# Start-up and early-chunk schedule of the scan layer: four row tiles normalised up front, larger hidden-state overflow buffer, deeper look-ahead, and stores moved between DMA queues

A Trainium2 kernel in raw Bass for eight cores, reviewed for correctness before it was run.

## The reference

~~~python
import numpy as np
import jax
import jax.numpy as jnp
def _softmax(x, axis=-1):
    return jax.nn.softmax(x, axis=axis)
def _gelu(x):
    return jax.nn.gelu(x, approximate=True)
def _silu(x):
    return jax.nn.silu(x)
def _sigmoid(x):
    return jax.nn.sigmoid(x)
def _layernorm(x, axis=-1, eps=1e-5):
    m = jnp.mean(x, axis=axis, keepdims=True)
    v = jnp.var(x, axis=axis, keepdims=True)
    return (x - m) / jnp.sqrt(v + eps)
def _scatter_add(tgt, idx, src, axis=0):
    return tgt.at[idx].add(src)
def _segment_sum(src, seg, n):
    return jax.ops.segment_sum(src, seg, n)
kernel_name = 'mk_sandwich_d1_jaxref_2048_ee11a4'
def setup_inputs(seed: int = 0):
    np.random.seed(seed)
    _w = jnp.asarray
    def _L0_attn_setup():
        import jax, jax.numpy as jnp
        import numpy as np
        B, T, C = (4, 4096, 2048)
        def _scan_op(a, bb):
            g_i, v_i = a
            g_j, v_j = bb
            return (g_j * g_i, g_j * v_i + v_j)
        key = jax.random.key(seed)
        k1, k2 = jax.random.split(key)
        x = jax.random.normal(k1, (B, T, C), dtype=jnp.float32)
        W = jax.random.normal(k2, (2 * C, C), dtype=jnp.float32) * (1.0 / np.sqrt(C))
        b = jnp.zeros((2 * C,), dtype=jnp.float32)
        return {'x': x, 'W': W, 'b': b}
    _L0_attn_in = _L0_attn_setup()
    def _L0_ffn_setup():
        import jax, jax.numpy as jnp
        import numpy as np
        B, S, D, H = (8, 4096, 2048, 5120)
        def ternarize_weight(w):
            abs_mean = jnp.maximum(jnp.mean(jnp.abs(w)), 1e-05)
            thr = 0.7 * abs_mean
            one = jnp.ones((), dtype=w.dtype)
            q = jnp.where(w > thr, one, jnp.where(w < -thr, -one, jnp.zeros((), dtype=w.dtype)))
            return w + jax.lax.stop_gradient(q * abs_mean - w)
        key = jax.random.key(seed)
        k1, k2, k3 = jax.random.split(key, 3)
        x = jax.random.normal(k1, (B, S, D), dtype=jnp.float32)
        w_fc = jax.random.normal(k2, (H, D), dtype=jnp.float32) / np.sqrt(D).astype(np.float32)
        w_proj = jax.random.normal(k3, (D, H), dtype=jnp.float32) / np.sqrt(H).astype(np.float32)
        return {'x': x, 'w_fc': w_fc, 'w_proj': w_proj}
    _L0_ffn_in = _L0_ffn_setup()
    _d = {
        "L0_attn_x": _L0_attn_in["x"],
        "L0_attn_W": _L0_attn_in["W"],
        "L0_attn_b": _L0_attn_in["b"],
        "L0_ffn_w_fc": _L0_ffn_in["w_fc"],
        "L0_ffn_w_proj": _L0_ffn_in["w_proj"],
    }
    _x0 = _d["L0_attn_x"]
    _d["L0_attn_x"] = jax.random.normal(jax.random.fold_in(jax.random.key(seed), 1), (16, 2048, 2048), dtype=_x0.dtype)
    del _x0
    return _d
def reference(L0_attn_x, L0_attn_W, L0_attn_b, L0_ffn_w_fc, L0_ffn_w_proj):
    def _L0_attn_ref(x, W, b):
        import jax, jax.numpy as jnp
        import numpy as np
        B, T, C = (4, 4096, 2048)
        def _scan_op(a, bb):
            g_i, v_i = a
            g_j, v_j = bb
            return (g_j * g_i, g_j * v_i + v_j)
        params = jnp.einsum('btc,dc->btd', x, W) + b
        gates, values = jnp.split(params, 2, axis=-1)
        gates = jax.nn.sigmoid(gates)
        values = jnp.tanh(values)
        _, hidden = jax.lax.associative_scan(_scan_op, (gates, values), axis=1)
        return hidden
    def _L0_ffn_ref(x, w_fc, w_proj):
        import jax, jax.numpy as jnp
        import numpy as np
        B, S, D, H = (8, 4096, 2048, 5120)
        def ternarize_weight(w):
            abs_mean = jnp.maximum(jnp.mean(jnp.abs(w)), 1e-05)
            thr = 0.7 * abs_mean
            one = jnp.ones((), dtype=w.dtype)
            q = jnp.where(w > thr, one, jnp.where(w < -thr, -one, jnp.zeros((), dtype=w.dtype)))
            return w + jax.lax.stop_gradient(q * abs_mean - w)
        h = jnp.einsum('bsd,hd->bsh', x, ternarize_weight(w_fc))
        h = jnp.square(jax.nn.relu(h))
        return jnp.einsum('bsh,dh->bsd', h, ternarize_weight(w_proj))
    x = L0_attn_x
    x = x + _layernorm(_L0_attn_ref(_layernorm(x, axis=-1), L0_attn_W, L0_attn_b), axis=-1)
    x = x + _layernorm(_L0_ffn_ref(_layernorm(x, axis=-1), L0_ffn_w_fc, L0_ffn_w_proj), axis=-1)
    return x
~~~

## The kernel before

This version passed the check below.

Parts that the change does not touch are left out, as marked.

~~~python
import contextlib
import numpy as np
import concourse.bass as bass
import concourse.mybir as mybir
from concourse.bass_utils import run_bass_kernel_spmd
F32 = mybir.dt.float32
BF16 = mybir.dt.bfloat16
FP8 = mybir.dt.float8e4
AF = mybir.ActivationFunctionType
ALU = mybir.AluOpType
AX = mybir.AxisListType
T, C, D, H = 4096, 2048, 4096, 5120
SEQ = 2048
EPS = 1e-5
P = 128
KC = C // P
NP = C // P
CHA = 256
NA = T // CHA
TA = CHA // P
CHF = 512
NF = T // CHF
TF = CHF // P
HT = H // P
NCB = C // 512
HG = 2
NW = 5
NST = 4
NPC = 5
HH = HT // 2
NS = 14
NZ = 7
QDT = FP8
class Line:
    def __init__(self, sem):
        self.sem, self.n, self.todo, self.seen = sem, 0, [], {}
    def wait(self, *marks):
        for m in marks:
            if m is None:
                continue
            if isinstance(m, list):
                self.wait(*m)
                continue
            sem, v = m
            if self.seen.get(sem.name, 0) >= v:
                continue
            self.seen[sem.name] = v
            self.todo.append(lambda e, sem=sem, v=v: e.wait_ge(sem, v))
    def do(self, f, *marks):
        self.wait(*marks)
        self.n += 1
        sem = self.sem
        self.todo.append(lambda e: f(e).then_inc(sem, 1))
        return (sem, self.n)
    def quiet(self, f, *marks):
        self.wait(*marks)
        self.todo.append(f)
    def dma(self, slot, f, *marks):
        self.wait(*marks)
        slot.n += 16
        sem, n = slot.sem, slot.n
        self.todo.append(lambda e: f(e).then_inc(sem, 16))
        return (sem, n)
    def play(self, e):
        for f in self.todo:
            f(e)
class Slot:
    def __init__(self, sem):
        self.sem, self.n = sem, 0
class op:
# ... lines 71 to 112 left out
def build_program():
    nc = bass.Bass("TRN2", target_bir_lowering=False)
    x_d = nc.dram_tensor("x", [T // P, P, C], F32, kind="ExternalInput").ap()
    w_d = nc.dram_tensor("W", [NP, 2, 2, P, 8 * P], F32, kind="ExternalInput").ap()
    bT_d = nc.dram_tensor("bT", [P, D // P], F32, kind="ExternalInput").ap()
    wfc_d = nc.dram_tensor("wfc", [HT, 2, P, 8 * P], F32, kind="ExternalInput").ap()
    wpj_d = nc.dram_tensor("wpj", [2, HH, 2, P, 2 * 512], F32, kind="ExternalInput").ap()
    id32_d = nc.dram_tensor("id32", [P, P], F32, kind="ExternalInput").ap()
    out_d = nc.dram_tensor("out", [T // P, P, C], F32, kind="ExternalOutput").ap()
    x1_d = nc.dram_tensor("x1_s", [T // P, P, C], F32).ap()
    qfc_d = nc.dram_tensor("qfc_s", [HT, P, KC * P], QDT).ap()
    xh_d = nc.dram_tensor("xh_s", [T // P, P, C], BF16).ap()
    w7_d = nc.dram_tensor("w7_s", [7, P, 2, HH, 512], QDT).ap()
    h_d = nc.dram_tensor("h_s", [T // P, P, HT * P], BF16).ap()
    est = contextlib.ExitStack()
    sem = lambda n: est.enter_context(nc.semaphore(n))
    slots = lambda n, k: [Slot(sem(f"{n}{i}")) for i in range(k)]
    with est:
        PE, DVE, ACT, POOL, SP = (Line(sem("s_" + n)) for n in ("pe", "dve", "act", "pool", "sp"))
        def sb(stack, n, s, d):
            return stack.enter_context(nc.sbuf_tensor(n, s, d))
# ... lines 134 to 144 left out
        sm = columns("sm", ("mv1", "mv2", "mv3", "mv4"), 2)
        s1 = columns("s1", ("ve1", "rs1", "nm1", "ve2", "rs2", "ve3", "rs3", "nm3", "ve4", "rs4", "sc4", "bs4"), 1)
        nm2 = sb(est, "nm2", [P, T // P], F32)
        cm = contextlib.ExitStack()
        xin = sb(cm, "xin", [P, C], F32)
        xn = sb(cm, "xn", [P, C], BF16)
        slab = [sb(cm, f"slab{i}", [P, 1024], F32) for i in range(3)]
        xr = sb(cm, "xr", [P, C], F32)
        qst = [sb(cm, f"qst{i}", [P, 1024], QDT) for i in range(3)]
        xn3 = sb(cm, "xn3", [P, C], BF16)
        cm.close()
        cp = contextlib.ExitStack()
        xb = [sb(cp, f"xb{i}", [P, C // 2], F32) for i in range(2)]
        y = [sb(cp, f"y{i}", [P, C], F32) for i in range(2)]
        hs1 = sb(cp, "hs1", [P, HH, P], BF16)
        pc_b = [sb(cp, f"pc{i}", [P, HH, P], BF16) for i in range(3, NPC)]
        cp.close()
        cw = contextlib.ExitStack()
        sb(cw, "gap0", [P, 12 * 1024], FP8)
        xr2 = sb(cw, "xr2", [P, C], F32)
        sb(cw, "gap1", [P, 12 * 1024], FP8)
        NX = 4
        hTx = sb(cw, "hTx", [P, NX, CHA], F32)
        cw.close()
        cf = contextlib.ExitStack()
        wx1 = sb(cf, "wx1", [P, 4, 3, 1024], QDT)
        sb(cf, "gap2", [P, 12 * 1024], FP8)
        hst_b = [sb(cf, f"hst_b{i}", [P, TF, HG, P], BF16) for i in range(NST)]
        wx2 = sb(cf, "wx2", [P, 1, 3, 1024], QDT)
        cf.close()
        sb(est, "below", [P, 39 * 1024], FP8)
        psA = [est.enter_context(nc.psum_tensor(f"psA{i}", [P, 512], F32)) for i in range(4)]
        psB = est.enter_context(nc.psum_tensor("psB", [P, 2048], F32))
        bankA = [t[:, :] for t in psA]
        bankB = [psB[:, i * 512:(i + 1) * 512] for i in range(4)]
        ra = contextlib.ExitStack()
        wt = sb(ra, "wt", [P, NP, 2, KC * P], BF16)
        xnT = [sb(ra, f"xnT{i}", [P, KC, CHA], BF16) for i in range(2)]
        gt = [sb(ra, f"gt{i}", [P, CHA], F32) for i in range(2)]
        NHT = 21
        hTr = sb(ra, "hTr", [P, NHT, CHA], F32)
        ra.close()
        rs = contextlib.ExitStack()
        sb(rs, "gap5", [P, 146 * 1024], FP8)
        xs = sb(rs, "xs", [P, C], F32)
        rs.close()
        rf = contextlib.ExitStack()
        xn1T0 = sb(rf, "xn1T0", [P, KC, CHF], BF16)
        zb = [sb(rf, f"zb{i}", [P, CHF], F32) for i in range(NZ)]
        wq = sb(rf, "wq", [P, HT, KC * P], QDT)
        xn1T1 = sb(rf, "xn1T1", [P, KC, CHF], BF16)
        q4 = [sb(rf, f"q4_{i}", [P, 4, 512], QDT) for i in range(2)]
        q5 = [sb(rf, f"q5_{i}", [P, 5, 512], QDT) for i in range(2)]
        tx = sb(rf, "tx", [P, KC // 2, CHF // 2], BF16)
        wx0 = sb(rf, "wx0", [P, 9, 3, 1024], QDT)
        rf.close()
        xn1T = [xn1T0, xn1T1]
        wx = [t[:, g] for t, n in ((wx0, 9), (wx1, 4), (wx2, 1)) for g in range(n)]
        rh = contextlib.ExitStack()
        sb(rh, "gap3", [P, 126 * 1024], FP8)
        hst_a = [sb(rh, f"hst_a{i}", [P, TF, HG, P], BF16) for i in range(NST)]
        rh.close()
# ... lines 207 to 209 left out
        w7 = {}
        w7_half = lambda m, c: w7.__setitem__((m, c), sb(rp, f"w7_{m}{c}", [P, HH, 512], QDT))
        w7_half(6, 1)
        for m in (3, 4, 1, 2):
            w7_half(m, 0)
            w7_half(m, 1)
        w7_half(6, 0)
        sb(rp, "gap4", [P, 6 * 1024], FP8)
        for m in (5, 7):
            w7_half(m, 0)
            w7_half(m, 1)
        rp.close()
        hsum = [hs0, hs1]
        d_c = slots("d_c", 1)[0]
        d_xh = slots("d_xh", 1)[0]
        d_w = slots("d_slab", NW)
        d_xin = slots("d_xin", 1)[0]
        d_tr = slots("d_tr", 2)
        d_xr = slots("d_xr", 2)
        d_xb = slots("d_xb", 2)
        d_st = slots("d_st", 2)
        d_q7 = slots("d_q7", 2)
        d_q = slots("d_q", 3)
        d_wq = slots("d_wq", 10)
        d_wp = slots("d_wp", 7)
        d_hs = slots("d_hs", NST)
        d_pc = slots("d_pc", NPC)
        SP.dma(d_c, op.dma_start(out=bT[:, :], in_=bT_d[:, :]))
        t_const = SP.dma(d_c, op.dma_start(out=id32[:, :], in_=id32_d[:, :]))
        t_half = DVE.do(op.memset(mhalf[:, :], -0.5))
        ring = {"at": 0, "of": 4}
# ... lines 241 to 250 left out
        xn1T_free = [None, None]
        free = {"xin": None, "xn": None, "nm1": None, "rs1": None, "rs2": None,
                "xn3": None, "nm3": None, "mv1": None, "mv3": None, "xr": None, "rs4": None, "sc4": None, "bs4": None}
        def scaling(n, st, src, t_in):
            mv, ve, rs, nm = sm[f"mv{n}"], s1[f"ve{n}"], s1[f"rs{n}"], s1[f"nm{n}"]
            for j in range(4):
                t = DVE.do(op.bn_stats(st[:, 6 * j:6 * j + 6], src[:, 512 * j:512 * j + 512]), t_in)
            t = DVE.do(op.bn_aggr(mv, st[:, :]), t, free[f"mv{n}"])
            DVE.do(op.tensor_scalar(out=ve, in0=mv[:, 1:2], scalar1=EPS, scalar2=None, op0=ALU.add), t)
            t = DVE.do(op.tensor_scalar(out=mv[:, 0:1], in0=mv[:, 0:1], scalar1=-1.0, scalar2=None, op0=ALU.mult), t)
            t = POOL.do(op.tensor_tensor(out=rs, in0=ve, in1=mhalf[:, :], op=ALU.pow), t, t_half, free[f"nm{n}"])
            t = POOL.do(op.tensor_tensor(out=nm, in0=mv[:, 0:1], in1=rs, op=ALU.mult), t)
            free[f"mv{n}"] = t
            return t
        def ln_stats(src, t_in):
            return scaling(1, st1, src, t_in)
        def ln_norm(src, t, out=None):
            free["nm1"] = t = ACT.do(op.activation(
                out=(xn if out is None else out)[:, :], in_=src[:, :], func=AF.Identity,
                bias=s1["nm1"], scale=s1["rs1"]), t, free["xn"] if out is None else None)
            return t
        def ln_transpose(n, t, src=None):
            k, tt = divmod(n, TA)
            t = SP.dma(d_tr[k % 2] if src is None else d_xb[1], op.dma_start(
                out=xnT[k % 2][:, :, tt * P:(tt + 1) * P], in_=(xn if src is None else src)[:, :], transpose=True),
                t, xnT_free[k % 2])
            if src is None:
                free["xn"] = t
            xnT_mark[k].append(t)
            return t
        def ln_load(n):
            return SP.dma(d_xin, op.dma_start(out=xin[:, :], in_=x_d[n]), free["xin"])
        def rows():
            t_in = ln_load(TA)
            yield
            for n in range(TA, T // P):
                t = ln_stats(xin, t_in)
                yield
                t = ln_norm(xin, t)
                free["xin"] = t
                yield
                if n + 1 < T // P:
                    t_in = ln_load(n + 1)
                yield
                ln_transpose(n, t)
                yield
        xh_mark = {}
        def x3_load(q, tiles=range(TF)):
            for tt in tiles:
                n = q * TF + tt
                xn1T_mark[q].append(SP.dma(d_tr[q % 2], op.dma_start(
                    out=xn1T[q % 2][:, :, tt * P:(tt + 1) * P], in_=xh_d[n], transpose=True),
                    xh_mark[n], xn1T_free[q % 2]))
        qfc_mark = {}
        stage = [s[:, :] for s in slab] + [xr[:, 0:1024], xr[:, 1024:2048]]
        slab_free = [None] * NW
        q_free = [None] * 3
        nslab = [0]
        def slab_load(src, n=3):
            i = nslab[0] % n
            nslab[0] += 1
            t = SP.dma(d_w[i], op.dma_start(out=stage[i], in_=src), slab_free[i])
            return i, t
        acc_free, acc_end = [None], [None]
        phase = [""]
        half = [False]
        def abs_pass(srcs):
            phase[0] = "abs"
            ahead = []
            for n in range(len(srcs)):
                while len(ahead) < min(3, len(srcs) - n):
                    ahead.append(slab_load(srcs[n + len(ahead)]))
                i, t = ahead.pop(0)
                acc_end[0] = slab_free[i] = ACT.do(op.activation(out=stage[i], in_=stage[i], func=AF.Abs,
                                                    accum_out=acc[:, n:n + 1]), t, acc_free[0])
                yield
        def tern_pass(srcs, thr, dst, marks):
            phase[0] = "tern"
            ahead = []
            def lower(n, i, t):
                return ACT.do(op.activation(out=qst[n % 3][:, :], in_=stage[i], func=AF.Sign, scale=1.0 - 2.0 ** -24,
                                            bias=thr, saturate=False), t, q_free[n % 3])
            def store(n, t):
                q_free[n % 3] = marks[n] = SP.dma(d_q[n % 3], op.dma_start(out=dst(n), in_=qst[n % 3][:, :]), t)
            done = None
            for n in range(len(srcs)):
                while len(ahead) < min(3, len(srcs) - n):
                    ahead.append(slab_load(srcs[n + len(ahead)]))
                i, t = ahead.pop(0)
                k = n % 3
                t = lower(n, i, t)
                if done is not None:
                    store(n - 1, done)
                half[0] = True
                yield
                half[0] = False
                slab_free[i] = done = DVE.do(op.scalar_tensor_tensor(
                    out=qst[k][:, :], in0=stage[i], scalar=thr, in1=qst[k][:, :],
                    op0=ALU.is_gt, op1=ALU.min, saturate=False), t)
                yield
            store(len(srcs) - 1, done)
        def mean_abs(n, am, thr, nthr):
            t = DVE.do(op.tensor_reduce(out=amc["red"][:, :], in_=acc[:, 0:n], axis=AX.X, op=ALU.add),
                       acc_end[0])
            acc_free[0] = t
            ones = stage[0][:, 0:P]
            t = DVE.do(op.memset(ones, 1.0), slab_free[0])
            yield
            yield
            yield
            key, bank = next_bank()
            slab_free[0] = t = PE.do(op.matmul(bank[:, 0:1], ones, amc["red"][:, :], start=True, stop=True),
                                     t, bank_free[key])
            yield
            t = DVE.do(op.tensor_scalar(out=amc[am][:, :], in0=bank[:, 0:1], scalar1=1.0 / (H * C),
                                        scalar2=EPS, op0=ALU.mult, op1=ALU.max), t)
# ... lines 367 to 369 left out
            t = DVE.do(op.tensor_scalar(out=amc[nthr][:, :], in0=amc[thr][:, :], scalar1=-1.0,
                                        scalar2=None, op0=ALU.mult), t)
            DVE.wait(t)
            ACT.wait(t)
        def prep_fc():
            fcs = [wfc_d[ht, k] for ht in range(HT) for k in range(2)]
            yield from abs_pass(fcs)
            yield from mean_abs(80, "am_fc", "thr_fc", "nthr_fc")
            yield from tern_pass(fcs, amc["thr_fc"][:, :],
                                 lambda n: qfc_d[n // 2][:, (n % 2) * 1024:(n % 2 + 1) * 1024], qfc_mark)
        q7_free = [[], []]
        q7_done = []
        def prep_pj(start):
# ... lines 383 to 385 left out
            t = DVE.do(op.tensor_scalar(out=amc["amsq_pj"][:, :], in0=amc["am_pj"][:, :],
                                        scalar1=amc["am_pj"][:, :], scalar2=None, op0=ALU.mult))
            DVE.wait(t, start)
            ACT.wait(start)
            phase[0] = "tern"
            ahead = []
            def q4_half(n):
                return q4[(n // 2) % 2][:, 2 * (n % 2):2 * (n % 2) + 2, :].rearrange("p a n -> p (a n)")
            def lower(n, i, t):
                return ACT.do(op.activation(out=q4_half(n), in_=stage[i], func=AF.Sign, scale=1.0 - 2.0 ** -24,
                                            bias=amc["thr_pj"][:, :], saturate=False), t, *q7_free[(n // 2) % 2])
# ... lines 397 to 403 left out
            for n in range(len(pjs)):
# ... lines 405 to 428 left out
                if ahead:
                    low = lower(n + 1, *ahead[0])
                yield
            store(2 * HH - 1, done)
            q7_done.extend(q7_free[0] + q7_free[1])
        w_mark = {}
        w_todo = [(j, r, k) for j in range(NP) for r in range(2) for k in range(2)]
        w_ahead = []
        def w_prefetch(n, depth):
# ... lines 438 to 440 left out
        def w_load():
            for n, (j, r, k) in enumerate(w_todo):
                w_prefetch(n, NW)
                i, t = w_ahead.pop(0)
                dst = wt[:, j, r, k * 1024:(k + 1) * 1024]
                if r == 0:
                    t = DVE.do(op.tensor_copy(out=dst, in_=stage[i]), t)
                else:
                    t = ACT.do(op.copy(out=dst, in_=stage[i]), t)
                slab_free[i] = t
                w_mark[j, r, k] = t
                if k == 1:
                    yield
        hT_mark = {}
        hT_free = [None] * (NHT + NX)
        gt_free = [None, None]
        gt_at, ngt = {}, [0]
        def hid(k, j):
            n = k * NP + j
            return NHT + n if n < NX else (n - NX) % NHT
        def hT(k, j, a, b):
            i = hid(k, j)
            return hTr[:, i, a:b] if i < NHT else hTx[:, i - NHT, a:b]
        def gemm1(k, j):
            key, bank = next_bank()
            PE.wait(bank_free[key], *xnT_mark[k])
            for role in range(2):
                if k == 0:
                    PE.wait(w_mark[j, role, 0], w_mark[j, role, 1])
                for ct in range(KC):
                    f = op.matmul(
                        bank[:, role * CHA:(role + 1) * CHA], wt[:, j, role, ct * P:(ct + 1) * P],
                        xnT[k % 2][:, ct, :], start=(ct == 0), stop=(ct == KC - 1))
                    if role == 1 and ct == KC - 1:
                        t = PE.do(f)
                    else:
                        PE.quiet(f)
            wt_read[j] = t
            if j == NP - 1:
                xnT_free[k % 2] = t
            return key, bank, t
        def scan(k, j, key, bank, t):
            n, i = ngt[0] % 2, hid(k, j)
            ngt[0] += 1
            if k % (SEQ // CHA) == 0:
                init, t0 = 0.0, None
            else:
                init, t0 = hT(k - 1, j, CHA - 1, CHA), hT_mark[k - 1, j]
            ACT.do(op.activation(out=gt[n][:, :], in_=bank[:, 0:CHA], func=AF.Sigmoid,
                                 bias=bT[:, j:j + 1]), t, t_const, gt_free[n])
            t = ACT.do(op.activation(out=hT(k, j, 0, CHA), in_=bank[:, CHA:2 * CHA], func=AF.Tanh,
                                     bias=bT[:, NP + j:NP + j + 1]), hT_free[i])
            bank_free[key] = t
            t = DVE.do(op.tensor_tensor_scan(
                out=hT(k, j, 0, CHA), data0=gt[n][:, :], data1=hT(k, j, 0, CHA), initial=init,
                op0=ALU.mult, op1=ALU.add), t, t0)
            gt_free[n] = t
            hT_mark[k, j] = t
        t_trans = {}
        def trans(k, tt, pairs):
            for j in pairs:
                i = hid(k, j)
                PE.wait(hT_mark[k, j], *(bank_free["B", b] for b in range(4)), t_const)
                t = PE.do(op.transpose(
                    psB[:, j * P:(j + 1) * P], hT(k, j, tt * P, (tt + 1) * P), id32[:, :]))
# ... lines 506 to 580 left out
        def fc(q, ht):
            key, bank = next_bank()
            PE.wait(bank_free[key], wq_mark[ht // 4], *xn1T_mark[q])
            for ct in range(KC):
                f = op.matmul(bank, wq[:, ht, ct * P:(ct + 1) * P], xn1T[q % 2][:, ct, :],
# ... lines 586 to 605 left out
        def wq_of(g, r, c):
            return wq[:, g + HH * (r - 1), (c - 1) * K2 * P:c * K2 * P]
        def wx_make(g, *marks):
            DVE.wait(wq_mark[g // 4], wq_mark[(g + HH) // 4], *marks)
            for n, (a, b) in enumerate((((1, 1), (2, 2)), ((1, 1), (1, 2)), ((2, 1), (2, 2)))):
                t = DVE.do(op.tensor_tensor(out=wx[g][:, n, :], in0=wq_of(g, *a), in1=wq_of(g, *b), op=ALU.add,
# ... lines 612 to 626 left out
        def t_make(q):
            x, o = xn1T[q % 2], xn1T[(q + 1) % 2]
            at["t"] = {3: b_of(o, 1, 1), 1: b_of(o, 1, 2), 7: b_of(o, 2, 1), 4: b_of(o, 2, 2), 6: tx[:, :, :],
                       5: b_of(x, 2, 2), 2: b_of(x, 1, 1)}
            DVE.wait(fc_read[HT - 1], st_end[0], *xn1T_mark[q])
            for m, a, b, o in ((3, (1, 2), (2, 2), ALU.subtract), (1, (1, 1), (2, 2), ALU.add),
                               (7, (2, 1), (2, 2), ALU.add), (4, (2, 1), (1, 1), ALU.subtract),
                               (6, (1, 1), (1, 2), ALU.add)):
                t_mark[q, m] = DVE.do(op.tensor_tensor(out=at["t"][m], in0=b_of(x, *a), in1=b_of(x, *b), op=o))
        def seven(q, g):
# ... lines 637 to 659 left out
            for m in (5, 2, 3, 1, 7, 4, 6):
                key, bank = next_bank()
                PE.wait(bank_free[key], t_mark.get((q, m)), wx_mark[g], wx_mark[g + 1])
                for s in range(2):
                    for ct in range(K2):
# ... lines 665 to 695 left out
        NPR = T // P // 2
# ... lines 697 to 703 left out
        st4_free = [None, None]
        def w7_load(m, *marks):
            for c in range(2):
                w7_mark[m] = SP.dma(d_wp[m - 1], op.dma_start(out=w7[m, c][:, :, :], in_=w7_d[W7_AT[m]][:, c]),
# ... lines 708 to 724 left out
        def product(p, m, use):
            raw = {3: 11, 4: 22}.get(m)
            if raw:
                lhs = a_of(p, raw)
                PE.wait(a_mark[p, raw // 10, raw % 10])
            else:
                i, t = s_mark[p, m]
                lhs = hsum[i]
                PE.wait(t)
            PE.wait(w7_mark[m])
            for c in range(2):
                key, bank = next_bank()
                PE.wait(bank_free[key])
                for ht in range(HH):
                    f = op.matmul(bank, lhs[:, ht, :], w7[m, c][:, ht, :], start=(ht == 0), stop=(ht == HH - 1))
# ... lines 740 to 765 left out
        def use1(c, bank, t):
            m = y_set(1, 1, c, bank, t)
            DVE.wait(m)
            return y_add(2, 2, c, bank, t)
        def use5(c, bank, t):
# ... lines 771 to 774 left out
        def use4(c, bank, t):
            m = y_set(2, 1, c, bank, t)
            DVE.wait(m)
            return y_add(1, 1, c, bank, t, "sub", last=True)
        def use2(c, bank, t):
# ... lines 780 to 783 left out
        def xb_load(t):
            for i in range(2):
                k = nxb[0] % 2
                nxb[0] += 1
                xb_mark[t, i] = SP.dma(d_xb[k], op.dma_start(out=xb[k][:, :], in_=x1_d[t][:, i * 1024:(i + 1) * 1024]),
                                       xb_free[k], x1_mark[t])
        def ln4(t, r, pieces):
            m = DVE.do(op.bn_aggr(sm["mv4"][:, :], st4[r - 1][:, :]), *(y_mark[r, h, c] for h in (1, 2) for c in (0, 1)),
                       free["bs4"])
            st4_free[r - 1] = m
            m = DVE.do(op.tensor_scalar(out=s1["ve4"][:, :], in0=sm["mv4"][:, 1:2],
                                        scalar1=amc["amsq_pj"][:, :], scalar2=EPS,
                                        op0=ALU.mult, op1=ALU.add), m)
            m = POOL.do(op.tensor_tensor(out=s1["rs4"][:, :], in0=s1["ve4"][:, :], in1=mhalf[:, :],
                                         op=ALU.pow), m, t_half, free["rs4"])
            m = DVE.do(op.tensor_scalar(out=s1["sc4"][:, :], in0=s1["rs4"][:, :],
                                        scalar1=amc["am_pj"][:, :], scalar2=None, op0=ALU.mult), m, free["sc4"])
            free["rs4"] = m
            mb = DVE.do(op.scalar_tensor_tensor(
                out=s1["bs4"][:, :], in0=sm["mv4"][:, 0:1], scalar=-1.0, in1=s1["sc4"][:, :],
                op0=ALU.mult, op1=ALU.mult), m, free["bs4"])
            mb = DVE.do(op.tensor_tensor(out=s1["bs4"][:, :], in0=s1["bs4"][:, :], in1=nm2[:, t:t + 1], op=ALU.add), mb)
            w = 1024 // pieces
            for i in range(2):
                x = xb[i]
                for j in range(pieces):
                    c = slice(j * w, (j + 1) * w)
                    cy = slice(i * 1024 + j * w, i * 1024 + (j + 1) * w)
                    m = ACT.do(op.activation(out=x[:, c], in_=x[:, c], func=AF.Identity,
                                             bias=s1["bs4"][:, :]), mb, xb_mark[t, i])
                    free["bs4"] = m
                    m = DVE.do(op.scalar_tensor_tensor(
                        out=x[:, c], in0=y[r - 1][:, cy], scalar=s1["sc4"][:, :], in1=x[:, c],
                        op0=ALU.mult, op1=ALU.add), m)
                    free["sc4"] = m
                    xb_free[i] = POOL.dma(d_st[i], op.dma_start(out=out_d[t][:, cy], in_=x[:, c]), m)
            y_free[r - 1] = [m]
        def pair(p):
            nxt = p + 1 < NPR
            m3 = product(p, 3, use3)
            if nxt:
                a_load(p + 1, 1, 1)
            a_sum(p, 5, 11, 12, ALU.add)
            product(p, 1, use1)
            xb_load(2 * p)
            t = a_sum(p, 7, 12, 22, ALU.subtract)
            pc_free.append((a_at[p, 1, 2], [t]))
            product(p, 5, use5)
            if nxt:
                a_load(p + 1, 2, 2)
            t2 = a_sum(p, 2, 21, 22, ALU.add)
# ... lines 835 to 848 left out
            product(p, 6, use6)
            ln4(2 * p + 1, 2, 1 if nxt else 2)
        def step(g, n=1):
            for _ in range(n):
                if g is None or next(g, "end") == "end":
                    return
        def drain(g):
            for _ in g:
                pass
        PREP = prep_fc()
        owed = [0.0]
        def prep_steps(g, rate):
            owed[0] += rate
            while owed[0] >= 1.0:
                owed[0] -= 1.0
                step(g)
        t_a = SP.dma(d_xin, op.dma_start(out=xin[:, :], in_=x_d[0]))
        t_b = SP.dma(d_xb[0], op.dma_start(out=xs[:, :], in_=x_d[1]))
        w_prefetch(0, NW)
        wl = w_load()
        t_a = ln_stats(xin, t_a)
        step(wl, 2)
        free["xin"] = t_a = ln_norm(xin, t_a)
        t_b = ln_stats(xs, t_b)
        ln_transpose(0, t_a)
        t_b = ln_norm(xs, t_b, xn3)
        hT_free[0:8] = [t_b] * 8
        step(wl, 1)
        hT_free[NHT + 3] = ln_transpose(1, t_b, xn3)
        ROWS = rows()
        step(ROWS)
        BACK = {3: "s0", 4: "t0", 5: "q0", 7: "s1 n0", 8: "x1", 11: "t1", 12: "q1", 14: "n1"}
        def back_do(back, parts):
            for p in parts.split():
                part = {"x": back.x, "s": back.s, "t": back.t_, "q": back.s3, "n": back.n3}[p[0]]
                part(int(p[1]))
        def back_slot(back, j):
            if j < 3:
                trans(back.k, 0, [12 + j])
            back_do(back, BACK.get(j, ""))
        def back_late(back, j):
            if j == 2:
                trans(back.k, 0, [15])
            if j == 5:
                trans(back.k, 1, range(NP))
        AHEAD = 9
        for j in range(NP):
            step(ROWS, {0: 2, 1: 2, 2: 2, 3: 2, 12: 1, 13: 1, 14: 1}.get(j, 0))
            step(wl, 2)
            if j >= 13:
                trans(0, 0, range(11) if j == 13 else [j - 3])
            scan(0, j, *gemm1(0, j))
            if j >= NP - AHEAD:
                scan(1, j - (NP - AHEAD), *gemm1(1, j - (NP - AHEAD)))
        back = Back(0)
        late = []
        for j in range(AHEAD, NP):
            n = j - AHEAD
            step(ROWS, {0: 2, 2: 2, 3: 1}.get(n, 0))
            if n == 0:
                trans(0, 0, [13, 14, 15])
            back_do(back, {0: "x0 x1", 1: "s0", 2: "t0", 3: "q0", 4: "s1 n0", 5: "t1", 6: "q1"}.get(n, ""))
            late.append((j, gemm1(1, j)))
            if n == 2:
                trans(0, 1, range(NP))
                free["xn3"] = t_trans[0, 1]
            if n >= 2:
                for m, g in late:
                    scan(1, m, *g)
                late = []
        q_free = [t_trans[0, 1]] * 3
        for k in range(2, NA):
            last = k == NA - 1
            for j in range(NP):
                if k == 2 and j == 0:
                    first, back = back, Back(1)
                    back_do(first, "n1")
                    back_do(back, "x0")
                    trans(1, 0, range(12))
                back_slot(back, j)
                if j >= 13:
                    trans(k, 0, {13: range(9), 14: (9, 10), 15: (11,)}[j])
                if last:
                    if j == 4:
                        xn1T_free[0] = wt_read[1]
                        x3_load(0)
                elif j in (0, 2, 3, 4, 8, 10, 11, 12):
                    step(ROWS)
                twice = phase[0] == "tern" and j in (6, 9)
                if phase[0] != "tern":
                    step(PREP, (k, j) > (2, 0))
                elif j in (1, 2, 6, 9, 10, 13, 14, 15):
                    step(PREP)
                if last and j in (11, 13):
                    wq_load((j - 11) // 2)
                g = gemm1(k, j)
                back_late(back, j)
                scan(k, j, *g)
                if half[0]:
                    step(PREP)
                if twice:
                    step(PREP, 2)
            back = Back(k)
            back_do(back, "x0")
        drain(PREP)
        xn1T_free[1] = wt_read[NP - 1]
        PREP2 = prep_pj(wt_read[NP - 1])
        def prep_two(rate):
            prep_steps(PREP2, rate)
            if half[0]:
                step(PREP2)
        for ht in range(HT):
            if ht < NP:
                back_slot(back, ht)
                if ht == NP - 1:
                    a_end = (PE.sem, PE.n), (DVE.sem, DVE.n), (ACT.sem, ACT.n), *q_free
            if ht in (15, 21, 27, 33):
                x3_load(1, [(ht - 15) // 6])
            if ht % 4 == 1 and ht < 32:
                wq_load(2 + ht // 4)
            if 17 <= ht < 17 + NS:
# ... lines 970 to 973 left out
            fc(0, ht)
            back_late(back, ht)
        q7_free[0] = q7_free[1] = [m for f in hst_free for m in f]
        hst_free = [[free["xr"]] + f for f in hst_free]
        ring["of"], ring["at"] = 8, 0
        plain = list(range(NS, HH)) + list(range(HH + NS, HT))
        FIRST = 2
        for q in range(1, NF):
# ... lines 982 to 990 left out
            for g in range(0, NS, 2):
                for n, _ in enumerate(seven(q, g)):
                    if not last and n < 6:
                        prep_two(0.34 if phase[0] == "abs" else 0.28)
            xn1T_free[(q + 1) % 2] = st_end[0]
            if last:
# ... lines 997 to 1003 left out
            for n, ht in enumerate(plain[FIRST:]):
                if not last:
                    if n == 0:
                        x3_load(q + 1)
                    if n < 8:
                        prep_two(1.6 if phase[0] == "abs" else 0.97)
                elif n == 6:
                    w7_load(4, fc_read[HH - 1])
                fc(q, ht)
        m_end = fc_read[HT - 1]
        z_end = (ACT.sem, ACT.n)
        h_end = [m for f in hst_free for m in f]
        w7_load(2, m_end)
        w7_load(6, m_end, z_end)
        pc_free += [(3, [*h_end, st_end[0]]), (4, [*h_end, st_end[0]])]
        a_load(0, 2, 1)
        s_free = [[z_end], h_end]
        xb_free = [st_end[0], st_end[0]]
        y_free = [[st_end[0], *slab_free[:3]], [st_end[0], *slab_free[:3]]]
        a_sum(0, 1, 11, 22, ALU.add)
        for p in range(NPR):
            pair(p)
        for s in d_st:
            SP.wait((s.sem, s.n))
            POOL.wait((s.sem, s.n))
        with nc.Block() as block:
            @block.sync
            def _(e):
                SP.play(e)
            @block.tensor
            def _(e):
                PE.play(e)
            @block.vector
            def _(e):
                DVE.play(e)
            @block.scalar
            def _(e):
                ACT.play(e)
# ... lines 1042 to 1045 left out
def kernel(L0_attn_x, L0_attn_W, L0_attn_b, L0_ffn_w_fc, L0_ffn_w_proj):
    f = lambda a: np.asarray(a, dtype=np.float32)
    x, W, b, wfc, wpj = map(f, (L0_attn_x, L0_attn_W, L0_attn_b, L0_ffn_w_fc, L0_ffn_w_proj))
    c = np.ascontiguousarray
    Wl = c(W.reshape(2, NP, P, 2, 8, P).transpose(1, 0, 3, 5, 4, 2)).reshape(NP, 2, 2, P, 8 * P)
    wfcl = c(wfc.reshape(HT, P, 2, 8, P).transpose(0, 2, 4, 3, 1)).reshape(HT, 2, P, 8 * P)
    wpjl = c(wpj.reshape(2, 2, 512, 2, HH, P).transpose(1, 4, 3, 5, 0, 2)).reshape(2, HH, 2, P, 1024)
# ... lines 1053 to 1056 left out
    for i in range(8):
        xs = c(x[2 * i:2 * i + 2]).reshape(T // P, P, C)
        in_maps.append(dict(x=xs, W=Wl, bT=bT, wfc=wfcl, wpj=wpjl, id32=id32))
    res = run_bass_kernel_spmd(nc, in_maps, core_ids=list(range(8)))
    outs = [np.asarray(r["out"]).reshape(2, SEQ, C) for r in res.results]
    return np.concatenate(outs, axis=0)
~~~

## The change

The change aims to shorten the start of the first layer by loading, normalising and transposing row tiles 0 to 3 before the main loop. Chunk 1 can then run twelve column groups ahead while the weights of chunk 0 are still arriving. To hold the extra hidden-state tiles, `hTx` grows from 4 to 7 slots over `qst` and `xn3`, `xs` moves to the last eight slots of `hTr`, and `hid` is remapped. The back-end schedule, the row pipeline and the `scan(k, 5)` position are re-timed to match. The ternary stores move to the ACT queue, and the last output pieces go through SP on their own semaphores.

~~~diff
--- before.py
+++ after.py
@@ -162,9 +162,9 @@
         cw = contextlib.ExitStack()
         sb(cw, "gap0", [P, 12 * 1024], FP8)
         xr2 = sb(cw, "xr2", [P, C], F32)
         sb(cw, "gap1", [P, 12 * 1024], FP8)
-        NX = 4
+        NX = 7
         hTx = sb(cw, "hTx", [P, NX, CHA], F32)
         cw.close()
         cf = contextlib.ExitStack()
         wx1 = sb(cf, "wx1", [P, 4, 3, 1024], QDT)
@@ -184,9 +184,9 @@
         NHT = 21
         hTr = sb(ra, "hTr", [P, NHT, CHA], F32)
         ra.close()
         rs = contextlib.ExitStack()
-        sb(rs, "gap5", [P, 146 * 1024], FP8)
+        sb(rs, "gap5", [P, 159 * 1024], FP8)
         xs = sb(rs, "xs", [P, C], F32)
         rs.close()
         rf = contextlib.ExitStack()
         xn1T0 = sb(rf, "xn1T0", [P, KC, CHF], BF16)
@@ -221,8 +221,9 @@
         rp.close()
         hsum = [hs0, hs1]
         d_c = slots("d_c", 1)[0]
         d_xh = slots("d_xh", 1)[0]
+        d_end = slots("d_end", 4)
         d_w = slots("d_slab", NW)
         d_xin = slots("d_xin", 1)[0]
         d_tr = slots("d_tr", 2)
         d_xr = slots("d_xr", 2)
@@ -263,12 +264,12 @@
             free[f"mv{n}"] = t
             return t
         def ln_stats(src, t_in):
             return scaling(1, st1, src, t_in)
-        def ln_norm(src, t, out=None):
+        def ln_norm(src, t, out=None, *marks):
             free["nm1"] = t = ACT.do(op.activation(
                 out=(xn if out is None else out)[:, :], in_=src[:, :], func=AF.Identity,
-                bias=s1["nm1"], scale=s1["rs1"]), t, free["xn"] if out is None else None)
+                bias=s1["nm1"], scale=s1["rs1"]), t, free["xn"] if out is None else None, *marks)
             return t
         def ln_transpose(n, t, src=None):
             k, tt = divmod(n, TA)
             t = SP.dma(d_tr[k % 2] if src is None else d_xb[1], op.dma_start(
@@ -280,20 +281,20 @@
             return t
         def ln_load(n):
             return SP.dma(d_xin, op.dma_start(out=xin[:, :], in_=x_d[n]), free["xin"])
         def rows():
-            t_in = ln_load(TA)
+            t_in = ln_load(2 * TA)
             yield
-            for n in range(TA, T // P):
+            for n in range(2 * TA, T // P):
                 t = ln_stats(xin, t_in)
                 yield
                 t = ln_norm(xin, t)
                 free["xin"] = t
                 yield
+                ln_transpose(n, t)
+                yield
                 if n + 1 < T // P:
                     t_in = ln_load(n + 1)
-                yield
-                ln_transpose(n, t)
                 yield
         xh_mark = {}
         def x3_load(q, tiles=range(TF)):
             for tt in tiles:
@@ -330,18 +331,18 @@
             def lower(n, i, t):
                 return ACT.do(op.activation(out=qst[n % 3][:, :], in_=stage[i], func=AF.Sign, scale=1.0 - 2.0 ** -24,
                                             bias=thr, saturate=False), t, q_free[n % 3])
             def store(n, t):
-                q_free[n % 3] = marks[n] = SP.dma(d_q[n % 3], op.dma_start(out=dst(n), in_=qst[n % 3][:, :]), t)
+                q_free[n % 3] = marks[n] = ACT.dma(d_q[n % 3], op.dma_start(out=dst(n), in_=qst[n % 3][:, :]), t)
             done = None
             for n in range(len(srcs)):
                 while len(ahead) < min(3, len(srcs) - n):
                     ahead.append(slab_load(srcs[n + len(ahead)]))
                 i, t = ahead.pop(0)
                 k = n % 3
-                t = lower(n, i, t)
                 if done is not None:
                     store(n - 1, done)
+                t = lower(n, i, t)
                 half[0] = True
                 yield
                 half[0] = False
                 slab_free[i] = done = DVE.do(op.scalar_tensor_tensor(
@@ -456,9 +457,13 @@
         gt_free = [None, None]
         gt_at, ngt = {}, [0]
         def hid(k, j):
             n = k * NP + j
-            return NHT + n if n < NX else (n - NX) % NHT
+            if n < 3:
+                return NHT + n
+            if NP - 4 <= n < NP:
+                return NHT + 3 + n - (NP - 4)
+            return n - 3 if n < NP else (n - NX) % NHT
         def hT(k, j, a, b):
             i = hid(k, j)
             return hTr[:, i, a:b] if i < NHT else hTx[:, i - NHT, a:b]
         def gemm1(k, j):
@@ -815,8 +820,11 @@
                     m = DVE.do(op.scalar_tensor_tensor(
                         out=x[:, c], in0=y[r - 1][:, cy], scalar=s1["sc4"][:, :], in1=x[:, c],
                         op0=ALU.mult, op1=ALU.add), m)
                     free["sc4"] = m
+                    if pieces == 2:
+                        SP.dma(d_end[2 * i + j], op.dma_start(out=out_d[t][:, cy], in_=x[:, c]), m)
+                        continue
                     xb_free[i] = POOL.dma(d_st[i], op.dma_start(out=out_d[t][:, cy], in_=x[:, c]), m)
             y_free[r - 1] = [m]
         def pair(p):
             nxt = p + 1 < NPR
@@ -866,19 +874,28 @@
         t_b = SP.dma(d_xb[0], op.dma_start(out=xs[:, :], in_=x_d[1]))
         w_prefetch(0, NW)
         wl = w_load()
         t_a = ln_stats(xin, t_a)
-        step(wl, 2)
+        step(wl)
         free["xin"] = t_a = ln_norm(xin, t_a)
+        ln_transpose(0, t_a)
+        t_a = ln_load(2)
         t_b = ln_stats(xs, t_b)
-        ln_transpose(0, t_a)
+        step(wl)
         t_b = ln_norm(xs, t_b, xn3)
-        hT_free[0:8] = [t_b] * 8
-        step(wl, 1)
-        hT_free[NHT + 3] = ln_transpose(1, t_b, xn3)
+        t_3 = ln_transpose(1, t_b, xn3)
+        t_b = SP.dma(d_xb[0], op.dma_start(out=xs[:, :], in_=x_d[3]), t_b)
+        step(wl)
+        t_a = ln_stats(xin, t_a)
+        free["xin"] = t_a = ln_norm(xin, t_a)
+        ln_transpose(2, t_a)
+        step(wl)
+        t_b = ln_stats(xs, t_b)
+        t_b = ln_norm(xs, t_b, xn3, t_3)
+        hT_free[13:NHT] = [t_b] * (NHT - 13)
+        hT_free[NHT + 3:] = [ln_transpose(3, t_b, xn3)] * 4
         ROWS = rows()
-        step(ROWS)
-        BACK = {3: "s0", 4: "t0", 5: "q0", 7: "s1 n0", 8: "x1", 11: "t1", 12: "q1", 14: "n1"}
+        BACK = {3: "s0", 4: "t0", 5: "q0", 7: "n0", 8: "x1 s1", 11: "t1", 12: "q1", 14: "n1"}
         def back_do(back, parts):
             for p in parts.split():
                 part = {"x": back.x, "s": back.s, "t": back.t_, "q": back.s3, "n": back.n3}[p[0]]
                 part(int(p[1]))
@@ -888,27 +905,27 @@
             back_do(back, BACK.get(j, ""))
         def back_late(back, j):
             if j == 2:
                 trans(back.k, 0, [15])
-            if j == 5:
+            if j == 6:
                 trans(back.k, 1, range(NP))
-        AHEAD = 9
+        AHEAD = 12
         for j in range(NP):
-            step(ROWS, {0: 2, 1: 2, 2: 2, 3: 2, 12: 1, 13: 1, 14: 1}.get(j, 0))
             step(wl, 2)
             if j >= 13:
                 trans(0, 0, range(11) if j == 13 else [j - 3])
             scan(0, j, *gemm1(0, j))
             if j >= NP - AHEAD:
                 scan(1, j - (NP - AHEAD), *gemm1(1, j - (NP - AHEAD)))
+            step(ROWS, {9: 1, 11: 2, 12: 1, 13: 1, 15: 2}.get(j, 0))
         back = Back(0)
         late = []
         for j in range(AHEAD, NP):
             n = j - AHEAD
-            step(ROWS, {0: 2, 2: 2, 3: 1}.get(n, 0))
+            step(ROWS, {0: 2}.get(n, 0))
             if n == 0:
                 trans(0, 0, [13, 14, 15])
-            back_do(back, {0: "x0 x1", 1: "s0", 2: "t0", 3: "q0", 4: "s1 n0", 5: "t1", 6: "q1"}.get(n, ""))
+            back_do(back, {0: "x0 x1", 1: "s0", 2: "t0", 3: "q0 s1"}[n])
             late.append((j, gemm1(1, j)))
             if n == 2:
                 trans(0, 1, range(NP))
                 free["xn3"] = t_trans[0, 1]
@@ -919,32 +936,43 @@
         q_free = [t_trans[0, 1]] * 3
         for k in range(2, NA):
             last = k == NA - 1
             for j in range(NP):
-                if k == 2 and j == 0:
-                    first, back = back, Back(1)
-                    back_do(first, "n1")
-                    back_do(back, "x0")
-                    trans(1, 0, range(12))
-                back_slot(back, j)
-                if j >= 13:
-                    trans(k, 0, {13: range(9), 14: (9, 10), 15: (11,)}[j])
+                if k == 2 and j < 3:
+                    if j == 0:
+                        first, back = back, Back(1)
+                        back_do(first, "t1 n0")
+                    if j == 1:
+                        back_do(first, "q1")
+                        back_do(back, "x0")
+                    if j == 2:
+                        back_do(first, "n1")
+                        trans(1, 0, range(15))
+                else:
+                    back_slot(back, j)
+                if j >= 14:
+                    trans(k, 0, {14: range(10), 15: (10, 11)}[j])
                 if last:
                     if j == 4:
                         xn1T_free[0] = wt_read[1]
                         x3_load(0)
-                elif j in (0, 2, 3, 4, 8, 10, 11, 12):
+                elif j in (0, 2, 3, 4, 7, 9, 10, 11):
                     step(ROWS)
                 twice = phase[0] == "tern" and j in (6, 9)
                 if phase[0] != "tern":
-                    step(PREP, (k, j) > (2, 0))
+                    step(PREP, (k, j) > (2, 1))
                 elif j in (1, 2, 6, 9, 10, 13, 14, 15):
                     step(PREP)
                 if last and j in (11, 13):
                     wq_load((j - 11) // 2)
                 g = gemm1(k, j)
                 back_late(back, j)
-                scan(k, j, *g)
+                if j == 5:
+                    wait5 = g
+                else:
+                    if j == 6:
+                        scan(k, 5, *wait5)
+                    scan(k, j, *g)
                 if half[0]:
                     step(PREP)
                 if twice:
                     step(PREP, 2)
@@ -1022,8 +1050,10 @@
         y_free = [[st_end[0], *slab_free[:3]], [st_end[0], *slab_free[:3]]]
         a_sum(0, 1, 11, 22, ALU.add)
         for p in range(NPR):
             pair(p)
+        for s in d_end:
+            SP.wait((s.sem, s.n))
         for s in d_st:
             SP.wait((s.sem, s.n))
             POOL.wait((s.sem, s.n))
         with nc.Block() as block:
~~~

## The check

The check is the build for the chip, then a run in the instruction-level simulator with its race detector on. The run must end, and the outputs must be finite and agree with the reference within bounds. The ways it can end:

A. it passes
B. a data race: two accesses to the same memory (SBUF, PSUM or DRAM) that nothing orders, a PSUM bank conflict among them
C. a semaphore race: a wait that different increments can meet, or an increment or clear that is not ordered with a wait and can change what the wait sees
D. deadlock or hang: instructions wait on each other for ever, whether the build finds the cycle, the simulator stops, or the run times out
E. NaN or inf turns up in an output or on the way
F. wrong values: finite, but they differ from the reference by more than the check allows
G. a read of memory that was never written or still holds another tile's data, or an access out of bounds
H. the build refuses the kernel: no space, an operand or instruction that the hardware rules do not allow, or a check of the builder such as low-precision accumulation
I. the chip stops the program with an error

## The review, before the run

**Row pipeline against `xnT` (least trusted).** `xnT` has two buffers, and tile n goes to `xnT[(n // 2) % 2]`. Tile 4 is chunk 2, so it overwrites columns 0–127 of `xnT[0]`, which chunk 0 reads. The only guard is `xnT_free[k % 2]` in `ln_transpose`. Its value is taken when the call is made. It is set only in `gemm1` under `if j == NP - 1`, so for buffer 0 first at `gemm1(0, 15)`.

The new `rows()` steps are:
- #1 load 4
- #2 stats 4
- #3 norm 4
- #4 transpose 4
- #5 load 5
- #6 stats 5
- #7 norm 5
- #8 transpose 5
- #9 load 6

The first loop steps it with `{9: 1, 11: 2, 12: 1, 13: 1, 15: 2}`. So #1 falls at j=9, #2 and #3 at j=11, #4 at j=12, #5 at j=13, and #6 and #7 at j=15.

`ln_transpose(4)` is therefore recorded after `gemm1(0, 12)`, while `xnT_free[0]` has never been set by a matmul. `wait` skips `None`. The DMA waits only for the ACT norm of tile 4, which sits on ACT after the activations of `scan(1, 7)`.

`gemm1(0, 13)`, `gemm1(0, 14)` and `gemm1(0, 15)` still read `xnT[0][:, ct, :]`, all 256 columns. No semaphore orders those PE reads, or the ones of `gemm1(0, 12)`, against the transpose's write. Values would be wrong too, because late column groups of chunk 0 would see tile 4's rows in place of tile 0's.

In the old table, step #13 (transpose 4) came in the second loop, after `gemm1(0, 15)`, so the guard was live. Transpose 5 (#8, second loop) is still guarded. From k=2 on, eight steps per chunk put transposes at j=3 and j=10, after the earlier chunk's last gemm, which is safe.

**`xn3` against `hTx` slots 3–6.** These slots now hold `hT(0, 12..15)`. `free["xn3"] = t_trans[0, 1]` covers the PE reads. `scan(1, 15)` also reads `hT(0, 15, 255:256)` on DVE as `init`, and `n0` follows its tanh on ACT. Scans 12–14 precede `q0` on DVE, so the POOL statistics order them. Nothing visible orders scan 15 before `n0`. `Back` is not shown, so this is a second suspicion only.

**Checked and found safe:**
- Space: `hTx` spans 32K+7K = 39K, equal to `below`. `xs` at 159K–167K is exactly slots 13–20, and `hT_free[13:NHT]` has eight entries.
- `hid`: (0,3..11) map to 0–8, (1,0..11) to 9–20 and (1,12) to 0. Counted in the tiles that `hTr` holds, reuse distance is 21 throughout.
- `scan(k, 5)` overwrites the slot of `hT(k-1, 0)`. It is deferred past `back_late` at j=6, where `trans(k-1, 1)` sets `hT_free`. With four ring banks the held bank is not reused before its scan.
- Preload: `xin` is reloaded behind ACT's norm (d_xin 32). `xs` is reloaded behind the norm of tile 1 (d_xb[0] 32). `xn3` is rewritten behind `t_3` (d_xb[1] 16), so no wait can be met by another DMA.
- Weights: four groups are loaded before the loop and two per j, always ahead of `gemm1(0, j)`.
- Ternary store on ACT: it waits for DVE of n-1, whose input is an earlier ACT instruction, so there is no cycle. `q_free` still covers reuse of `qst`.
- `PREP` starts at (2,2), after `first`'s `n1`, which suits the `xr2` overlay on slabs 0 and 1.
- Transposes of chunk 1: `range(15)` plus `[15]` gives 16. Later chunks get 10+2+3+1 = 16.
- `d_end`: four semaphores for the four final pieces seen, each waited for at the end by SP.

Numerics, dtypes and operand shapes are otherwise unchanged. No new instruction kind appears, apart from a DMA issued from ACT, which the Trainium skill's page on DMA bandwidth and descriptors allows as HWDGE.

The race detector should report the unordered write to `xnT[0]` before any output comparison.

Chances: A 4%, B 88%, C 1%, D 1%, E 0.5%, F 4%, G 0.5%, H 0.5%, I 0.5%.

Forecast: B.

## The result

The version failed with a data race.

~~~text
RaceCondition: Single-core race (core 0)
WRITE(xnT0) without proper synchronization with prior op READ(xnT0) which is PE instruction #732, but this WRITE is only synchronized with PE instructions through #640. The current op is SDMA packets on HWDGE queue of SP (qSPDynamicHW) engines 0,1,2,3,4,5,6,7,8,9,10,11,12,13,14,15 (#75 on engine 0).
Prior Instruction I-2267 :  PE Matmult out=[dt.float32@psA2_set+256:[[512, 128], [1, 256]]] in=[dt.bfloat16@xnT0_set:[[4096, 128], [1, 256]], dt.bfloat16@wt_set+55296:[[65536, 128], [1, 128]]] start_tensor_calc=True stop_tensor_calc=False tile_size=(128, 128) tile_position=(0, 0) 
Current Instruction I-182 :  SP DmaTransposeAnt out=[dt.bfloat16@xnT0_set:[[4096, 128], [256, 16], [1, 128]]] in=[dt.bfloat16@xn_set:[[2048, 128], [1, 2048]]] tile_src_rows=16 tile_src_cols=128  update:S[d_tr0]+=16
~~~

## The repair

A later version passed the same check. Against the failing version:

~~~diff
--- before.py
+++ after.py
@@ -276,21 +276,21 @@
                 out=xnT[k % 2][:, :, tt * P:(tt + 1) * P], in_=(xn if src is None else src)[:, :], transpose=True),
                 t, xnT_free[k % 2])
             if src is None:
                 free["xn"] = t
             xnT_mark[k].append(t)
             return t
         def ln_load(n):
             return SP.dma(d_xin, op.dma_start(out=xin[:, :], in_=x_d[n]), free["xin"])
         def rows():
-            t_in = ln_load(2 * TA)
+            t_in = ln_load(3 * TA)
             yield
-            for n in range(2 * TA, T // P):
+            for n in range(3 * TA, T // P):
                 t = ln_stats(xin, t_in)
                 yield
                 t = ln_norm(xin, t)
                 free["xin"] = t
                 yield
                 ln_transpose(n, t)
                 yield
                 if n + 1 < T // P:
                     t_in = ln_load(n + 1)
@@ -910,42 +910,57 @@
                 trans(back.k, 1, range(NP))
         AHEAD = 12
         for j in range(NP):
             step(wl, 2)
             if j >= 13:
                 trans(0, 0, range(11) if j == 13 else [j - 3])
             scan(0, j, *gemm1(0, j))
             if j >= NP - AHEAD:
                 scan(1, j - (NP - AHEAD), *gemm1(1, j - (NP - AHEAD)))
-            step(ROWS, {9: 1, 11: 2, 12: 1, 13: 1, 15: 2}.get(j, 0))
+            if j == 4:
+                t_a = ln_load(4)
+            if j == 7:
+                free["xin"] = t_a = ln_norm(xin, ln_stats(xin, t_a))
+            if j == 8:
+                t_b = ln_load(5)
+            if j == 13:
+                t_b = ln_stats(xin, t_b)
+            if j == 15:
+                ln_transpose(4, t_a)
         back = Back(0)
         late = []
         for j in range(AHEAD, NP):
             n = j - AHEAD
-            step(ROWS, {0: 2}.get(n, 0))
+            if n == 0:
+                free["xin"] = t_b = ln_norm(xin, t_b)
+            if n == 1:
+                ln_transpose(5, t_b)
+            if n == 2:
+                step(ROWS)
             if n == 0:
                 trans(0, 0, [13, 14, 15])
             back_do(back, {0: "x0 x1", 1: "s0", 2: "t0", 3: "q0 s1"}[n])
             late.append((j, gemm1(1, j)))
             if n == 2:
                 trans(0, 1, range(NP))
                 free["xn3"] = t_trans[0, 1]
             if n >= 2:
                 for m, g in late:
                     scan(1, m, *g)
                 late = []
         q_free = [t_trans[0, 1]] * 3
         for k in range(2, NA):
             last = k == NA - 1
             for j in range(NP):
                 if k == 2 and j < 3:
                     if j == 0:
                         first, back = back, Back(1)
+                        free["xn3"] = [t_trans[0, 1], hT_mark[1, NP - 1]]
                         back_do(first, "t1 n0")
                     if j == 1:
                         back_do(first, "q1")
                         back_do(back, "x0")
                     if j == 2:
                         back_do(first, "n1")
                         trans(1, 0, range(15))
                 else:
                     back_slot(back, j)
~~~

## Which parts matter

Each of these was run through the same check:

- only the part of the repair at lines 919 to 919 (from `step(ROWS, {9: 1, 11: 2, 12: 1, 13: 1, 15: 2}.get(j, 0))`) of the failing version: failed with a data race ("RaceCondition: Single-core race (core 0) / WRITE(xin) without proper synchronization with prior op READ(xin) which is DVE instruction #93, but this WRITE is only synchronized with DVE instructions through #90. The current op is SDMA packets on HWDGE queue of SP (qSPDynamicHW) engines 0,1,2,3,4,5,6,7,8,9,10,11,12,13,14,15 (#77 on engine 0). / Prior Instruction I-23428 : DVE BNStats out=[dt.float32@st1_set:[[24, 128], [1, 6]]] in=[dt.float32@xin_set:[[2048, 128], [1, 512]]]  update:S[s_dve]++1")
- the repair without its part at lines 924 to 924 (from `step(ROWS, {0: 2}.get(n, 0))`) of the failing version: failed with a data race ("RaceCondition: Single-core race (core 0) / WRITE(xin) without proper synchronization with prior op READ(xin) which is DVE instruction #93, but this WRITE is only synchronized with DVE instructions through #90. The current op is SDMA packets on HWDGE queue of SP (qSPDynamicHW) engines 0,1,2,3,4,5,6,7,8,9,10,11,12,13,14,15 (#77 on engine 0). / Prior Instruction I-23429 : DVE BNStats out=[dt.float32@st1_set:[[24, 128], [1, 6]]] in=[dt.float32@xin_set:[[2048, 128], [1, 512]]]  update:S[s_dve]++1")
- the repair without its part at lines 943 to 943 (from `back_do(first, "t1 n0")`) of the failing version: failed with a data race ("RaceCondition: Single-core race (core 0) / READ(hTx) without proper synchronization with prior op WRITE(xn3) which is Activation instruction #103, but this READ is only synchronized with Activation instructions through #102. / Prior Instruction I-28028 : ACT Activation out=[dt.bfloat16@xn3_set:[[2048, 128], [1, 2048]]] in=[dt.float32@xr_set:[[2048, 128], [1, 2048]], dt.float32@s1_set+7:[[12, 128], [1, 1]], dt.float32@s1_set+6:[[12, 128], [1, 1]], 0] func=ActivationFunctionType.Identity  update:S[s_act]++1")
- only the part of the repair at lines 285 to 287 (from `t_in = ln_load(2 * TA)`) of the failing version: failed with a data race, as before
- only the part of the repair at lines 924 to 924 (from `step(ROWS, {0: 2}.get(n, 0))`) of the failing version: failed with a data race, as before
- only the part of the repair at lines 943 to 943 (from `back_do(first, "t1 n0")`) of the failing version: failed with a data race, as before

## Why

**The fault.** Tile 4, the first tile of chunk 2, is transposed into `xnT[0]` while chunk 0's last column groups still have to read that buffer. Two things meet here.

- The guard in `ln_transpose` is `xnT_free[k % 2]`, read when the call is recorded. For buffer 0 it is first set by `gemm1(0, 15)`, under `if j == NP - 1`. Until then it is `None`, and `Line.wait` skips `None`.
- `rows()` now starts at `2 * TA`, and its fourth step is `ln_transpose(4, t)`. The table `{9: 1, 11: 2, 12: 1, 13: 1, 15: 2}` puts steps 2 and 3 (stats, norm) at j=11 and step 4 at j=12. `gemm1(0, 13)`, `gemm1(0, 14)` and `gemm1(0, 15)` are recorded later.

**The numbers.** A `gemm1` is 32 matmuls. Trips 0 to 3 hold one each and trips 4 to 11 two each, which makes 20 gemms and 640 instructions. The last is `gemm1(1, 7)`. The norm of tile 4 follows `scan(1, 7)` on ACT, so waiting for it orders the DMA behind PE #640 and no further.

Trip 12 brings the count to 704, and the 11 transposes at j=13 bring it to 715. Role 0 of `gemm1(0, 13)` is 716–731, so #732 is role 1, ct=0. The weight offset agrees: 55296 = 13·4096 + 2048. The reads of `gemm1(0, 12)` are equally unordered. Why the tool names #732 instead is not settled.

**What cures it.** In the part at 919, `ln_transpose(4, t_a)` moves to `if j == 15`, after `gemm1(0, 15)`, so the guard is a real mark on the buffer's last reader. That orders the write; it does not merely quiet the checker. The run of this part alone no longer reports `xnT0`. The parts at 285, 924 and 943, each alone, still fail as before.

**What must go with it.** The run of 919 alone fails on `xin`. There the second loop still calls `step(ROWS, {0: 2}.get(n, 0))`, whose load waits on `free["xin"]` from tile 4's norm, while tile 5's stats read `xin`.

Counting DVE from `t_half` and assuming the omitted lines add none, #93 is tile 5's first `bn_stats`. #90 is the last weight copy on DVE, which `gemm1(0, 15)` waits for, and tile 4's transpose on SP waits for that gemm. The part at 924 records tile 5's norm, which renews `free["xin"]`, before the next load; leaving it out gives the same message but for the instruction id. This race belongs to the partly repaired versions, not to the failing one.

The part at 285 keeps `rows()` from handling tiles 4 and 5 again. The repair without it is not run.

**A second fault in the same change.** The repair without 943 fails between the write of `xn3` and a read of `hTx`. The new `hid` puts `hT(0, 15)` in slot 6 of `hTx`, which lies on `xn3`. `scan(1, 15)` on DVE reads its last column as `init`, while `n0` on ACT rewrites `xn3` while `free["xn3"]`, as far as the shown code goes, holds only `t_trans[0, 1]`.

An ACT count, assuming `Back` adds none before `n0`, makes #102 the Tanh of `scan(1, 15)` and #103 the norm of `n0`. Adding `hT_mark[1, NP - 1]` to `free["xn3"]` orders them. The failing version has the same lines, so this race most likely stood behind the first, though no run shows it there.

The other parts of the change appear in no repair and no message. Whether the output values would have differed is not shown.

## On a chip

Yes, it could do harm: the DMA and the matmuls are ordered by nothing, and the Trainium skill's page on the architecture's big picture calls unsynchronised access to the same memory by independent engines a real hazard. If the transpose landed early, the last column groups of chunk 0 would multiply tile 4's rows in place of tile 0's, with nothing in the code to notice it. How often that timing occurs on a chip is not shown.

## The review in hindsight

The forecast and its cause were right. The deciding step was to number the steps of `rows()` against the new table and then ask what `xnT_free[0]` held at that moment: "`ln_transpose(4)` is therefore recorded after `gemm1(0, 12)`, while `xnT_free[0]` has never been set by a matmul."

It also placed the norm "after the activations of `scan(1, 7)`", which fits the tool's #640, the last matmul of `gemm1(1, 7)`. It listed `gemm1(0, 13)` among the unordered readers, and that gemm holds #732.

The second suspicion, "Nothing visible orders scan 15 before `n0`", was held back because `Back` is left out. The run of the repair without 943 bears it out. No real flaw shows in the review.

## What to carry to other kernels

Where waits are recorded in program order, a guard variable protects only if the last reader was recorded before the writer. When a producer is moved earlier, look up what the guard holds at the new place, and treat `None` as no wait at all. When buffers are laid over one another afresh, list every reader of the old contents, a scan's one-column initial value included, and check that the new writer's wait covers each. Moving one step of a load, stats, norm and transpose pipeline also means checking the free mark of its input buffer, as the `xin` race of the partial repair shows.
